# A change to a kernel

A Trainium2 kernel in raw Bass. Each change is traced through the code before it is run; then its result is given, and at the end why.

## The inputs

From the reference program:

~~~python
kernel_name = 'mk_conv_preact_d2_conv_nchw256_r2_f67811'
~~~

The reference program's inputs, by name, type and shape:

~~~text
x: float32 [2, 128, 128, 128]
L0_conv_qkv_w: float32 [384, 128]
L0_conv_qkv_b: float32 [384]
L0_conv_proj_w: float32 [128, 128]
L0_conv_proj_b: float32 [128]
L0_conv_bias_table: float32 [961, 8]
L1_conv_value_proj_w: float32 [128, 128]
L1_conv_value_proj_b: float32 [128]
L1_conv_offset_mask_w: float32 [216, 128]
L1_conv_offset_mask_b: float32 [216]
L1_conv_output_proj_w: float32 [128, 128]
L1_conv_output_proj_b: float32 [128]
~~~

## The kernel

This version passes the check below. Parts that the changes do not touch are left out, as marked.

~~~python
from contextlib import ExitStack
import concourse.bass as bass
from concourse import mybir
ALU = mybir.AluOpType
ACT = mybir.ActivationFunctionType
AX = mybir.AxisListType
F32 = mybir.dt.float32
BF16 = mybir.dt.bfloat16
I32 = mybir.dt.int32
U32 = mybir.dt.uint32
U16 = mybir.dt.uint16
B, C, H, W = 2, 128, 128, 128
PIX = H * W
P = 128
# ... lines 15 to 19 left out
PAIRS = B * (H // WS) * (W // WS) // 2
# ... lines 21 to 26 left out
SCALE = float(HD) ** -0.5
# ... lines 28 to 34 left out
CHUNK = 4 * W
KS = 3
K2 = KS * KS
G = 8
CG = C // G
OM = 3 * K2 * G
KG = K2 * G
TAPS = KS + 2
PAD = TAPS // 2
RING_S = 2
RING_F = 2
XP = W + 2 * PAD + 3
YP = H + 2 * PAD
COLS = 4
GROUPS = W // COLS
LAG = 1
RES_LAG = 2
HALVES = COLS // 2
TAP_W = TAPS * TAPS * G
RING = 8
AHEAD_V = RING - 1
INFO = 4
LEAD = 6
RING_O = 8
EPOCH = 4
EPOCHS = GROUPS // EPOCH
# ... lines 61 to 66 stand in the diff
    def __init__(self, q, half, epoch, place):
        self.q, self.half, self.epoch, self.place = q, half, epoch, place
    def on(self, d):
        to = self.place + d
        return Spot(self.q + d, self.half + to // 2 - self.place // 2, self.epoch + to // EPOCH - self.place // EPOCH,
                    to % RING_O)
    def epoch_slot(self):
        return self.place // EPOCH
    def has(self, d):
        return not isinstance(self.q, int) or 0 <= self.q + d < GROUPS
def first_spot(q):
    return Spot(q, q // 2, q // EPOCH, q % RING_O)
def start_counts(eng, sems):
    for s in sems:
        eng.sem_inc(s, 1)
def group_matrix(nc, pool, ctx, mat, ready):
    v = mat[:].rearrange("p (j i) -> p j i", i=4)
    nc.gpsimd.memset(mat[:], 0.25).then_inc(ready, 1)
    pool.wait_ge(ready, count(1))
    nc.gpsimd.affine_select(out=v, in_=v, compare_op=ALU.is_ge, fill=0.0, base=0,
                            pattern=[[-4, P // 4], [0, 4]], channel_multiplier=1).then_inc(ready, 1)
# ... lines 88 to 95 left out
def group_scales(nc, dve, moments, gst, gv, scale, shift, step, s0, part, p0, root, r0):
    nc.vector.tensor_copy(gst[:], moments).then_inc(step, 1)
    dve.wait_ge(step, count(s0 + 1))
    nc.vector.tensor_tensor(gv[:, 3:4], gst[:, 0:1], gst[:, 0:1], ALU.mult).then_inc(step, 1)
    dve.wait_ge(step, count(s0 + 2))
    nc.vector.tensor_tensor(gv[:, 2:3], gst[:, 1:2], gv[:, 3:4], ALU.subtract).then_inc(step, 1)
    dve.wait_ge(step, count(s0 + 3))
    nc.vector.tensor_scalar(gv[:, 0:1], gv[:, 2:3], GN_EPS, None, ALU.add).then_inc(part, 1)
    dve.wait_ge(root, count(r0 + 1))
    dve.wait_ge(part, count(p0 + 1))
    nc.vector.reciprocal(gv[:, 2:3], gv[:, 1:2]).then_inc(step, 1)
    dve.wait_ge(step, count(s0 + 4))
    nc.vector.tensor_tensor(gv[:, 3:4], gv[:, 2:3], gv[:, 2:3], ALU.mult).then_inc(step, 1)
    dve.wait_ge(step, count(s0 + 5))
    nc.vector.tensor_tensor(gv[:, 3:4], gv[:, 3:4], gv[:, 0:1], ALU.mult).then_inc(step, 1)
    dve.wait_ge(step, count(s0 + 6))
    nc.vector.tensor_scalar(gv[:, 3:4], gv[:, 3:4], -0.5, 1.5, ALU.mult, ALU.add).then_inc(step, 1)
    dve.wait_ge(step, count(s0 + 7))
    nc.vector.tensor_tensor(scale, gv[:, 2:3], gv[:, 3:4], ALU.mult).then_inc(step, 1)
    dve.wait_ge(step, count(s0 + 8))
    nc.vector.tensor_tensor(gv[:, 3:4], gst[:, 0:1], scale, ALU.mult).then_inc(step, 1)
    dve.wait_ge(step, count(s0 + 9))
    nc.vector.tensor_scalar(shift, gv[:, 3:4], -1.0, None, ALU.mult).then_inc(part, 1)
# ... lines 119 to 128 stand in the diff
            return ctx.enter_context(nc.sbuf_tensor(name, shape, dt))
        counted = []
        def sem(name):
            counted.append(ctx.enter_context(nc.semaphore(name)))
            return counted[-1]
        wqkv_sb = sb("wqkv_sb", [P, 3 * C])
        bqkv_sb = sb("bqkv_sb", [P, 3])
        bqn_sb = sb("bqn_sb", [P, 1])
        bv_sb = sb("bv_sb", [P, C])
        ident = sb("a_ident", [P, P])
        gmat = sb("a_gmat", [P, P])
        nbias = sb("nbias", [P, NH, 2, NT])
        stats_in = sb("a_stats_in", [P, 2, 2048])
        bn = sb("a_bn", [P, PIX // 512, 6])
        mv = sb("a_mv", [P, 2])
        ex = sb("a_ex", [P, 2])
        gst = sb("a_gst", [P, 2])
        gv = sb("a_gv", [P, 4])
        gn = sb("a_gn", [P, B, 2])
        gnp = sb("a_gnp", [P, 2])
        strips = sb("strips", [P, 2 * WS * W])
# ... lines 150 to 162 left out
        on = sb("on", [P, 4, 2, C])
        info_int = sb("info_int", [EPOCH * COLS, INFO, KG], I32)
        info = sb("info", [EPOCH * COLS, KG, INFO])
# ... lines 166 to 173 left out
        info_step = sem("info_step")
# ... lines 175 to 222 left out
        def token_rows(dram, p, w, half):
            strip = p // 4
            at = strip * (WS * W * C) + half * (NT // 2 // WS * W * C) + ((p % 4) * 2 + w) * (WS * C)
            return bass.AP(dram.tensor, dram.offset + at, [[W * C, NT // 2 // WS], [C, WS], [1, C]])
        @block.sync
        def _(sp):
            start_counts(sp, counted)
            for t, src in ((wqkv_sb, w_qkv), (bqkv_sb, b_qkv)):
                sp.dma_start(t[:], src).then_inc(weights_in, 16)
            sp.dma_start(bv_sb[:], bv_row.partition_broadcast(P)).then_inc(weights_in, 16)
            for xq in range(WS):
                src = bass.AP(rel_rev.tensor, rel_rev.offset + WS - 1 - xq, [[REL, NH * REL], [1, WS]])
                dst = rel_rows[xq].rearrange("(r k) -> r k", k=WS)
                sp.dma_start(dst, src).then_inc(rows_out, 16)
            for b in range(B):
                for n in range(NSTAT):
                    i = b * NSTAT + n
                    if i >= 2:
                        sp.wait_ge(st_used, count(i - 1))
                    sp.dma_start(stats_in[:, i % 2, :], x_chan[b][:, n * 2048:(n + 1) * 2048]) \
                      .then_inc(st_in[i % 2], 16)
            sp.wait_ge(rows_out, count(16 * WS))
            for yq in range(WS):
                half, row = yq // 8, yq % 8
                src = bass.AP(rel_rows.tensor, rel_rows.offset + (WS - 1 - yq) * WS,
                              [[NH * REL * WS, WS], [REL * WS, NH], [1, NT]])
                sp.dma_start(nbias[row * WS:(row + 1) * WS, :, half, :], src).then_inc(bias_in, 16)
            for n in range(6):
                if n >= 2:
# ... lines 252 to 258 stand in the diff
            sp.wait_ge(no_ready, count(1))
            def store_parts(p, par):
                sp.wait_ge(split_step, count(4 * p + 4))
                sp.sem_inc(sp_passed, 1)
                sp.wait_ge(stack_in, count(16 * 2 * len(TERMS) * (p - 1)))
                sp.dma_start(parts_dram[par], parts[:].rearrange("p a b n -> p (a b n)")).then_inc(parts_out, 16)
            def restack(p, par):
                sp.wait_ge(parts_out, count(16 * p + 16))
                sp.sem_inc(sp_passed, 1)
                sp.wait_ge(s_done, count(SLOTS * (p - 1)))
                for t, (tq, tk) in enumerate(TERMS):
                    for qk_i, part in ((0, tq), (1, tk)):
                        row = 3 * 2 * 2 * NT
                        src = bass.AP(parts_dram.tensor,
                                      parts_dram.offset + par * P * row + (part * 2 + qk_i) * 2 * NT,
                                      [[row, HD], [HD * row, NH], [1, 2 * NT]])
                        sp.dma_start(stack[t * HD:(t + 1) * HD, par, qk_i], src).then_inc(stack_in, 16)
            def store(p, w, par):
                sp.wait_ge(norm_done, count(2 * (2 * p + w) + 2))
                for half in range(2):
                    sp.dma_start(token_rows(attended, p, w, half), on[:, 2 * par + w, half, :]) \
                      .then_inc(y_out[par], 16)
            def pair(p, par, first=False, left=AHEAD):
                sp.dma_start(bass.AP(far_sums.tensor, far_sums.offset + p * (P * NOTHING), [[NOTHING, P], [1, NOTHING]]),
                             nothing[:]).then_inc(far_cleared, 16)
                if left == AHEAD:
# ... lines 285 to 287 left out
                    sp.dma_start(strips[:, bass.ds(((p + 6) % 8) * CHUNK, CHUNK)],
                                 bass.AP(x.tensor, x.offset + (q // 32) * (C * PIX) + (q % 32) * CHUNK,
# ... lines 290 to 312 left out
        def _(pool):
# ... lines 314 to 319 left out
            sample_info(nc, pool, info[:], info_int, info_step)
            def normalise(p, par):
                pool.wait_ge(chunk_in[par], count(16 * (p // 2 + 2)))
                pool.wait_ge(chunk_in[1 - par], count(16 * (p // 2 + 2 + par)))
                src = strips[:, bass.ds(((p // 4) % 2) * (WS * W) + (p % 4) * 2 * WS, (WS - 1) * W + 2 * WS)]
                src = bass.AP(src.tensor, src.offset, [src.ap[0], [W, WS], [WS, 2], [1, WS]])
                dst = xraw[:].rearrange("p (w r c) -> p r w c", w=2, r=WS)
                pool.wait_ge(xn_ready, count(p))
                pool.sem_inc(pool_passed, 1)
                nc.gpsimd.tensor_copy(dst, src).then_inc(win_copied, 1)
                nc.gpsimd.tensor_copy(gnp[:], gn[:, bass.ds(p // 32, 1), :]).then_inc(gnp_ready, 1)
                pool.wait_ge(win_copied, count(p + 1))
                pool.sem_inc(pool_passed, 1)
                pool.wait_ge(gnp_ready, count(p + 1))
                pool.sem_inc(pool_passed, 1)
                pool.wait_ge(v_done, count(p - 1))
                pool.sem_inc(pool_passed, 1)
                nc.gpsimd.tensor_scalar(xn[:, par, :], xraw[:], gnp[:, 0:1], gnp[:, 1:2],
                                        ALU.mult, ALU.add).then_inc(xn_ready, 1)
            def split(p):
# ... lines 340 to 342 left out
                pool.sem_inc(pool_passed, 1)
                nc.gpsimd.tensor_copy(parts[:, 0], qk[:]).then_inc(split_step, 1)
                pool.wait_ge(split_step, count(4 * p + 1))
                pool.sem_inc(pool_passed, 1)
                nc.gpsimd.tensor_tensor(rest[:], qk[:], parts[:, 0], ALU.subtract).then_inc(split_step, 1)
                pool.wait_ge(split_step, count(4 * p + 2))
                pool.sem_inc(pool_passed, 1)
                nc.gpsimd.tensor_copy(parts[:, 1], rest[:]).then_inc(split_step, 1)
                pool.wait_ge(split_step, count(4 * p + 3))
                pool.sem_inc(pool_passed, 1)
                nc.gpsimd.tensor_tensor(parts[:, 2], rest[:], parts[:, 1], ALU.subtract).then_inc(split_step, 1)
# ... lines 354 to 530 left out
        def _(dve):
            for b in range(B):
# ... lines 533 to 542 left out
                nc.vector.scalar_tensor_tensor(out=ex[:, 1:2], in0=mv[:, 0:1], scalar=mv[:, 0:1], in1=mv[:, 1:2],
                                               op0=ALU.mult, op1=ALU.add).then_inc(gn_step, 1)
# ... lines 545 to 549 left out
            nc.vector.tensor_scalar(nbias[:].rearrange("p h a k -> p (h a k)"),
                                    nbias[:].rearrange("p h a k -> p (h a k)"), -1.0, None,
                                    ALU.mult).then_inc(bias_neg, 1)
# ... lines 553 to 555 left out
            def read_v(p, par):
                dve.wait_ge(v_done, count(p + 1))
                dve.wait_ge(pv_done, count(4 * (p - 1)))
                nc.vector.tensor_tensor(va[:, par, :, :, 0:HD],
                                        qkv_ps[:].rearrange("p (n h c) -> p n h c", n=4, h=NH),
                                        bv_sb[:].rearrange("p (h c) -> p h c", h=NH).unsqueeze(1)
                                        .to_broadcast([P, 4, NH, HD]),
                                        ALU.add).then_inc(v_read, 1)
            def bias_max(p, n):
# ... lines 565 to 567 left out
                dve.sem_inc(dve_passed, 1)
                for half in range(2):
                    ins = nc.vector.tensor_tensor_reduce(
                        out=sbias[:, n % SBIAS, half, :], in0=s_ps[:, n % 2, half, :], in1=nbias[:, h, half, :],
                        scale=1.0, scalar=3.0e38, op0=ALU.add, op1=ALU.min,
# ... lines 573 to 578 left out
            def norm(win, w, par, k):
# ... lines 580 to 585 left out
                for half in range(2):
                    nc.vector.tensor_tensor(on[:, 2 * par + w, half, :].rearrange("p (h c) -> p h c", h=NH),
                                            x_view[:, half, :, 0:HD],
                                            rsum[:, half * NH:(half + 1) * NH].unsqueeze(2)
                                            .to_broadcast([P, NH, HD]), ALU.mult).then_inc(norm_done, 1)
# ... lines 591 to 614 left out
def deformable(nc, x, attended, w_proj, bproj_row, w_value, bv_row, w_om, bom_row, w_out, b_out, vals, off_out, info_out, far_sums, out):
    with ExitStack() as ctx:
        def sb(name, shape, dt=F32):
            return ctx.enter_context(nc.sbuf_tensor(name, shape, dt))
        counted = []
# ... lines 620 to 623 left out
        bproj_sb = sb("bproj_sb", [P, W])
# ... lines 625 to 637 left out
        gmat = sb("d_gmat", [P, P])
        ones = sb("ones", [P, 1], BF16)
        one_col = sb("one_col", [P, 3])
        x1 = sb("x1", [P, PIX])
        bn = sb("d_bn", [P, PIX // 512, 6])
        mv = sb("d_mv", [P, 2])
        ex = sb("d_ex", [P, 2])
        gst = sb("d_gst", [P, 2])
        gv = sb("d_gv", [P, 4])
        gn = sb("d_gn", [P, 2])
        xn = sb("d_xn", [P, 2, COLS, H])
        vring = sb("vring", [P, RING, TAPS * C])
        att = vring[:, 0:2, 0:COLS * C].rearrange("p s (r c) -> p s r c", c=C)
        vrow = vring[:, 2:4, 0:COLS * C].rearrange("p s (r c) -> p s r c", c=C)
        off = sb("off", [P, RING_O, COLS, KG, 3])
        hat = sb("hat", [P, 3, COLS, 2 * KG])
        size = sb("size", [P, COLS, 2 * KG])
        reach = sb("reach", [P, COLS, KG])
        keytab = sb("keytab", [P, KE], U16)
        keys = sb("keys", [P, RING_E, KE])
        top = sb("top", [P, 8])
# ... lines 659 to 665 stand in the diff
        rounds = sb("rounds", [1, RING_E], I32)
        mf = sb("mf", [P, RING_O, COLS, KG])
        my = sb("my", [P, 3, COLS, KG])
        tt = sb("tt", [P, 3, 3, COLS, KG])
        prod = sb("prod", [P, 2, TAPS, TAPS * C])
        zeros = prod[:, 0].rearrange("p t c -> p (t c)")[:, 0:YP * C // 16]
        ssum = sb("ssum", [P, RING_S, COLS * H])
        fsum = sb("fsum", [P, RING_F, COLS, C])
        scratch = prod[:, 1].rearrange("p t c -> p (t c)")[:, 0:KE].bitcast(I32)
        row_at = sb("row_at", [P, 1])
        first_at = sb("first_at", [P, EPOCHS, 2])
        sum_at = sb("sum_at", [P, B * EPOCHS])
        pos = sb("pos", [P, 2], I32)
        is_far = sb("is_far", [P, 1])
# ... lines 680 to 697 stand in the diff
        key_sum = sb("key_sum", [1, KI])
        key_left = sb("key_left", [1, KI], I32)
        om_ps = ctx.enter_context(nc.psum_tensor("om_ps", [P, 2, 512], F32))
        sum_ps = ctx.enter_context(nc.psum_tensor("sum_ps", [P, 2, COLS * H], F32))
        wt_ps = ctx.enter_context(nc.psum_tensor("wt_ps", [P, HALVES, 512], F32))
        out_ps = ctx.enter_context(nc.psum_tensor("out_ps", [P, COLS * H], F32))
        few_ps = ctx.enter_context(nc.psum_tensor("few_ps", [P, 512], F32))
        cnt_ps, a_ps = few_ps[:, 0:8], few_ps[:, 8:16]
        w_in = sem("w_in")
        pad_out = sem("pad_out")
        consts = sem("consts")
        ones_ready = sem("ones_ready")
        zeros_ready = sem("zeros_ready")
        d_id = sem("d_id")
        d_gm = sem("d_gm")
        x_in = sem("x_in")
        att_in = [sem("att_in0"), sem("att_in1")]
        a_done = sem("a_done")
        a_read = sem("a_read")
        b_added = sem("b_added")
        x1_ready = sem("x1_ready")
# ... lines 719 to 736 left out
        key_ready = sem("key_ready")
# ... lines 738 to 757 left out
        far_step = ctx.enter_context(nc.semaphore("far_step"))
        gathered = ctx.enter_context(nc.semaphore("gathered"))
        fetched = ctx.enter_context(nc.semaphore("fetched"))
        scattered = ctx.enter_context(nc.semaphore("scattered"))
# ... lines 762 to 766 left out
        cols = x1[:].rearrange("p (y x) -> p x y", x=W)
        NA = H // COLS
        LOADS = ((W + AHEAD_V + 1) // 2, (W + AHEAD_V) // 2)
        def at(dram, offset, dims):
            return bass.AP(dram.tensor, dram.offset + offset, dims)
# ... lines 772 to 784 left out
        def _(sp):
            start_counts(sp, counted)
            sp.sem_inc(off_stored, 16 * RING_O)
# ... lines 788 to 793 left out
            for col in (*range(PAD), *range(PAD + W, XP)):
                sp.dma_start(at(vals, col * YP * C, [[YP * C // 16, 16], [1, YP * C // 16]]),
                             zeros[0:16, :]).then_inc(pad_out, 16)
            for row in (0, PAD + H):
                sp.dma_start(at(vals, (PAD * YP + row) * C, [[YP * C, W], [1, PAD * C]]),
                             zeros[:, 0:PAD * C]).then_inc(pad_out, 16)
            NPAD = XP - W + 2
            sp.wait_ge(pad_out, count(16 * NPAD))
            with sp.Fori(0, B) as b:
# ... lines 803 to 806 left out
                with sp.Fori(0, NA // 2) as i:
                    for par in range(2):
                        a = b * NA + 2 * i + par
                        sp.wait_ge(a_done, count(a))
                        sp.sem_inc(sp_passed, 1)
                        sp.wait_ge(att_in[par], count(8 * (a - par)))
                        sp.sem_inc(sp_passed, 1)
                        sp.dma_start(att[:, par], at(attended, a * (COLS * W * C), [[C, P], [W * C, COLS], [1, C]])) \
                          .then_inc(att_in[par], 16)
                with sp.Fori(0, GROUPS // 2) as i:
                    for par in range(2):
                        v = b * GROUPS + 2 * i + par
                        sp.wait_ge(vrow_ready, count(v + 2))
                        sp.dma_start(at(vals, ((PAD + (2 * i + par) * COLS) * YP + PAD) * C,
                                        [[C, P], [YP * C, COLS], [1, C]]), vrow[:, par]).then_inc(vrow_out[par], 16)
                for par in range(2):
                    sp.wait_ge(vrow_out[par], count((b + 1) * (8 * GROUPS)))
                def load_column(n, slot, earlier):
                    sp.wait_ge(v_in[slot % 2], count(16 * earlier))
                    sp.sem_inc(sp_passed, 1)
                    sp.dma_start(vring[:, slot], at(vals, n * (YP * C), [[C, P], [1, TAPS * C]])) \
                      .then_inc(v_in[slot % 2], 16)
                def store_offsets(s):
                    n = b * GROUPS + s.q
                    sp.wait_ge(off_ready, count(n + 1))
                    sp.sem_inc(sp_passed, 1)
                    sp.wait_ge(far_done, count(b * EPOCHS + s.epoch + 1))
                    sp.sem_inc(sp_passed, 1)
                    sp.wait_ge(off_stored, count(16 * (n + RING_O)))
                    sp.dma_start(at(off_out[s.epoch_slot()], s.place % EPOCH * (KI * 3), [[KE * 3, P], [1, KI * 3]]),
                                 off[:, s.place].rearrange("p r k t -> p (r k t)")).then_inc(off_stored, 16)
                def load_far(s):
                    par = s.place % 2
                    sp.wait_ge(far_done, count(b * EPOCHS + s.epoch + 1 + RING_E))
                    sp.sem_inc(sp_passed, 1)
                    sp.wait_ge(t_done, count(b * GROUPS + s.q + 1))
                    sp.wait_ge(f_in[par], count(16 * (b * (GROUPS // 2) + s.half)))
                    sp.sem_inc(sp_passed, 1)
                    sp.dma_start(fsum[:, par], at(far_sums, (b * GROUPS + s.q) * (COLS * H * C),
                                                               [[C, P], [H * C, COLS], [1, C]])).then_inc(f_in[par], 16)
# ... lines 847 to 850 left out
                def columns(s):
                    for r in range(COLS):
                        n = COLS * s.q + r
                        sp.wait_ge(prod_ready, count(2 * (b * W + n)))
# ... lines 855 to 867 left out
        def _(pool):
# ... lines 869 to 875 left out
            n_const = 0
            one = [[1, 1]]
            for dst, pattern, base, mult in (
                    (keytab[:], [[1, KE]], 1, 0),
                    (row_at[:], one, 0, KE),
                    (sum_at[:], [[EPOCH * COLS * H * G, B * EPOCHS]], 0, G),
                    (first_at[:, :, 0], [[EPOCH * COLS, EPOCHS]], 0, 0),
                    (first_at[:, :, 1], [[0, EPOCHS]], 0, 1)):
                src = scratch[0:dst.shape[0], 0:dst.shape[1]]
                nc.gpsimd.iota(src, pattern=pattern, base=base, channel_multiplier=mult).then_inc(consts, 1)
                pool.wait_ge(consts, count(n_const + 1))
                nc.gpsimd.tensor_copy(dst, src).then_inc(consts, 1)
                pool.wait_ge(consts, count(n_const + 2))
                n_const += 2
            pool.wait_ge(w_in, count(16 * 8))
            nc.gpsimd.memset(bom_rows[:], 0.0).then_inc(bias_split, 1)
            nc.gpsimd.memset(bom_ones[:], 0.0).then_inc(bias_split, 1)
            nc.gpsimd.memset(no_col[:], 0.0).then_inc(bias_split, 1)
            nc.gpsimd.tensor_copy(bom_hi[:], bom_sb[:]).then_inc(bias_split, 1)
            pool.wait_ge(bias_split, count(4))
            nc.gpsimd.tensor_tensor(bom_sb[:], bom_sb[:], bom_hi[:], ALU.subtract).then_inc(bias_split, 1)
            pool.wait_ge(bias_split, count(5))
            nc.gpsimd.tensor_copy(bom_mid[:], bom_sb[:]).then_inc(bias_split, 1)
            pool.wait_ge(bias_split, count(6))
            nc.gpsimd.tensor_tensor(bom_lo[:], bom_sb[:], bom_mid[:], ALU.subtract).then_inc(bias_split, 1)
            pool.wait_ge(bias_split, count(7))
            for n, part in enumerate((bom_hi, bom_mid, bom_lo)):
# ... lines 903 to 908 stand in the diff
                pool.sem_inc(pool_passed, 1)
                with pool.Fori(0, NA) as i:
# ... lines 911 to 917 stand in the diff
                def settle():
                    pool.wait_ge(far_step, steps[0])
                def then(ins):
                    step(ins)
                    settle()
# ... lines 923 to 972 stand in the diff
                        then(nc.gpsimd.tensor_copy(some_keys[:], keys[:, slot, bass.ds(u * KI, KI)]))
                        then(nc.gpsimd.tensor_scalar(rest[:], some_keys[:], least[:, slot:slot + 1], None, ALU.is_lt))
                        then(nc.gpsimd.tensor_tensor(some_keys[:], some_keys[:], rest[:], ALU.mult))
                        then(nc.gpsimd.tensor_reduce(key_sum[:], some_keys[:], AX.C, ALU.add))
                        then(nc.gpsimd.tensor_copy(key_left[:], key_sum[:]))
                        with pool.Fori(0, KI) as j:
                            left = pool.value_load(key_left[0:1, bass.ds(j, 1)], min_val=0, max_val=P * KE)
                            with pool.If(left > 0):
                                restart()
                                then(nc.gpsimd.tensor_copy(is_far[:], some_keys[:, bass.ds(j, 1)]))
                                then(nc.gpsimd.tensor_scalar(idxf[:], is_far[:], 1.0, 1.0, ALU.max, ALU.subtract))
# ... lines 984 to 990 stand in the diff
                        pool.wait_ge(cnt_ready, count(b * EPOCHS + e + 1))
                        pool.sem_inc(pool_passed, 1)
                        n_rounds = pool.value_load(rounds[0:1, slot:slot + 1], min_val=0, max_val=8)
# ... lines 994 to 1006 stand in the diff
            pe.wait_ge(w_in, count(16 * 8))
            pe.wait_ge(d_id, count(2))
            pe.wait_ge(d_gm, count(3))
            pe.wait_ge(ones_ready, count(4))
            pe.wait_ge(bias_split, count(13))
            for ahead in (a_done, v_done):
                pe.sem_inc(ahead, 1)
            pe.sem_inc(sum_done, 2 * 2)
            pe.sem_inc(t_done, RING_F)
            with pe.Fori(0, B) as b:
                with pe.Fori(0, NA // 2) as i:
                    for par in range(2):
                        a = b * NA + 2 * i + par
                        pe.wait_ge(att_in[par], count(8 * (a - par) + 16))
                        pe.wait_ge(a_read, count(a))
                        for r in range(COLS):
                            mm = nc.tensor.matmul(sum_ps[:, par, r * W:(r + 1) * W], att[:, par, r, :], wproj_sb[:],
                                                  start=True, stop=True)
                        mm.then_inc(a_done, 1)
                pe.wait_ge(g_step, count(3 * b + 3))
# ... lines 1027 to 1036 left out
                def offsets(q, par):
# ... lines 1038 to 1040 left out
                    for half in range(HALVES):
                        nc.tensor.matmul(om_ps[:, half, 0:2 * OM].rearrange("p (r o) -> p r o", r=2), bom_ones[:],
                                         bom_rows[:].unsqueeze(1).to_broadcast([P, 2, OM]), start=True, stop=False)
# ... lines 1044 to 1047 left out
                def weights(q, half):
                    n = b * GROUPS + q
                    pe.wait_ge(tt_ready, count(n + 1))
                    if not isinstance(q, int) or q > 0:
                        pe.wait_ge(prod_ready, count(2 * (b * W + COLS * q + 2 * half + 2 - COLS)))
                    nc.tensor.matmul(wt_ps[:, half, 0:2 * TAP_W], bom_ones[:], no_col[:].to_broadcast([P, 2 * TAP_W]),
                                     start=True, stop=False)
                    acc = wt_ps[:, half, 0:2 * TAP_W].rearrange("p (r a k) -> p r a k", r=2, a=TAPS)
                    for jx in range(3):
                        for jy in range(3):
                            mm = nc.tensor.matmul(acc[:, :, jx:jx + KS, jy * G:(jy + KS) * G], ident[:],
# ... lines 1059 to 1062 left out
                def count_far(epoch):
                    n = b * EPOCHS + epoch
# ... lines 1065 to 1068 left out
                def taps(q, par, r):
                    n = b * W + q * COLS + r
                    if r == 0:
                        pe.wait_ge(ssum_ready, count(b * GROUPS + q))
                    for piece, (first, last) in enumerate(tap_pieces(par, r)):
                        pe.wait_ge(prod_ready, count(2 * n + piece + 1))
                        for dx in range(first, last):
                            for dy in range(TAPS):
                                mm = nc.tensor.matmul(sum_ps[:, par, r * H:(r + 1) * H],
                                                      prod[:, r % 2, dx, dy * C:(dy + 1) * C], ident[:],
                                                      start=(r + dx + dy == 0), stop=False, is_transpose=True)
                        mm.then_inc(sum_done, 1)
                def turn(s):
                    par = s.place % 2
                    pe.wait_ge(f_in[par], count(16 * (b * (GROUPS // 2) + s.half + 1)))
                    for r in range(COLS):
                        mm = nc.tensor.matmul(sum_ps[:, par, r * H:(r + 1) * H], fsum[:, s.place % RING_F, r, :], ident[:],
# ... lines 1086 to 1118 left out
        def _(act):
            act.wait_ge(ones_ready, count(4))
            act.sem_inc(ssum_ready, 1)
            with act.Fori(0, B) as b:
# ... lines 1123 to 1125 left out
                with act.Fori(0, GROUPS // 2) as i:
                    for par in range(2):
                        v = b * GROUPS + 2 * i + par
                        act.wait_ge(v_done, count(v))
                        nc.scalar.activation(xn[:, par], cols[:, bass.ds((2 * i + par) * COLS, COLS), :],
                                             ACT.Identity, bias=gn[:, 1:2], scale=gn[:, 0:1]).then_inc(vn_ready, 1)
                act.wait_ge(v_done, count((b + 1) * GROUPS + 1))
                def normalise(q, par, older):
                    act.wait_ge(om_done, count(older))
                    src = cols[:, q * COLS:(q + 1) * COLS, :] if isinstance(q, int) else \
                        cols[:, bass.ds(q * COLS, COLS), :]
# ... lines 1137 to 1142 left out
                def read_offsets(s):
# ... lines 1144 to 1146 left out
                    act.sem_inc(act_passed, 1)
# ... lines 1148 to 1188 left out
        def _(dve):
            dve.wait_ge(w_in, count(16 * 8))
            for ahead in (a_read, vrow_ready):
                dve.sem_inc(ahead, 1)
            NORM, STEPS = 9, 1
            with dve.Fori(0, B) as b:
                with dve.Fori(0, NA // 2) as i:
                    for par in range(2):
# ... lines 1197 to 1200 left out
                        rows = x1[:, bass.ds(ai * (COLS * W), COLS * W)]
                        nc.vector.tensor_tensor(rows, sum_ps[:, par], rows, ALU.add).then_inc(a_read, 1)
                        dve.wait_ge(a_read, count(a + 2))
                        nc.vector.bn_stats(bn[:, bass.ds(ai, 1), :].rearrange("p a b -> p (a b)"), rows) \
                          .then_inc(x1_ready, 1)
                dve.wait_ge(x1_ready, count(NA * (b + 1)))
                dve.sem_inc(dve_passed, 1)
# ... lines 1208 to 1210 left out
                nc.vector.scalar_tensor_tensor(out=ex[:, 1:2], in0=mv[:, 0:1], scalar=mv[:, 0:1], in1=mv[:, 1:2],
                                               op0=ALU.mult, op1=ALU.add).then_inc(g_step, 1)
# ... lines 1213 to 1215 left out
                with dve.Fori(0, GROUPS // 2) as i:
                    for par in range(2):
# ... lines 1218 to 1220 left out
                        nc.vector.tensor_tensor(vrow[:, par], sum_ps[:, par].rearrange("p (r c) -> p r c", c=C),
                                                bvalue_sb[:].unsqueeze(1).to_broadcast([P, COLS, C]),
                                                ALU.add).then_inc(vrow_ready, 1)
                def find_far(s):
# ... lines 1225 to 1227 left out
                    if u == 0:
                        dve.wait_ge(far_done, count(b * EPOCHS + s.epoch + 1))
                    nc.vector.tensor_tensor(reach[:], size[:, :, 0:KG], size[:, :, KG:], ALU.max).then_inc(det_step, 1)
                    dve.wait_ge(det_step, count(3 * n + 1))
                    nc.vector.scalar_tensor_tensor(out=mf[:, s.place], in0=reach[:], scalar=1.0,
                                                   in1=off[:, s.place, :, :, 2],
                                                   op0=ALU.is_le, op1=ALU.mult).then_inc(det_step, 1)
                    nc.vector.scalar_tensor_tensor(
                        out=keys[:, s.epoch_slot(), u * KI:(u + 1) * KI].rearrange("p (r k) -> p r k", k=KG),
                        in0=reach[:], scalar=1.0,
                        in1=keytab[:, u * KI:(u + 1) * KI].rearrange("p (r k) -> p r k", k=KG),
                        op0=ALU.is_gt, op1=ALU.mult).then_inc(det_step, 1)
                def flags(s):
                    n, slot = b * EPOCHS + s.epoch, s.epoch_slot()
                    dve.wait_ge(det_step, count(3 * (b * GROUPS + s.q) + 3))
                    dve.sem_inc(dve_passed, 1)
                    nc.vector.max(top[:], keys[:, slot]).then_inc(top_ready, 1)
                    dve.wait_ge(top_ready, count(n + 1))
                    dve.wait_ge(cnt_done, count(n))
                    nc.vector.tensor_scalar(flag[:], top[:], 0.5, None, ALU.is_gt).then_inc(flag_ready, 1)
                    nc.vector.tensor_scalar(far[:, slot], top[:], 0.5, None, ALU.is_gt).then_inc(key_ready, 1)
# ... lines 1249 to 1256 stand in the diff
                    dve.wait_ge(cnt_done, count(n + 1))
                    nc.vector.tensor_scalar(some[:], cnt_ps[0:1, 0:8], 0.5, None, ALU.is_gt).then_inc(cnt_step, 1)
                    dve.wait_ge(cnt_step, count(2 * n + 1))
                    nc.vector.tensor_reduce(total[:], some[:], AX.X, ALU.add).then_inc(cnt_step, 1)
                    dve.wait_ge(cnt_step, count(2 * n + 2))
                    dve.wait_ge(key_ready, count(5 * n + 5))
                    nc.vector.tensor_copy(rounds[:, slot:slot + 1], total[:]).then_inc(cnt_ready, 1)
                def tap_terms(s):
                    n = b * GROUPS + s.q
                    c = b * (NORM + STEPS * GROUPS) + NORM + STEPS * s.q
                    dve.wait_ge(hat_ready, count(3 * n + 3))
                    dve.wait_ge(det_step, count(3 * n + 2))
                    nc.vector.tensor_tensor(my[:], hat[:, :, :, KG:], mf[:, s.place].unsqueeze(1)
                                            .to_broadcast([P, 3, COLS, KG]), ALU.mult).then_inc(coef_step, 1)
                    dve.wait_ge(coef_step, count(c + 1))
                    dve.wait_ge(wt_ready, count(2 * n))
                    for jx in range(3):
                        ins = nc.vector.tensor_tensor(tt[:, jx], hat[:, jx, :, 0:KG].unsqueeze(1)
                                                      .to_broadcast([P, 3, COLS, KG]), my[:], ALU.mult)
                    ins.then_inc(tt_ready, 1)
                def products(q, par, r):
                    slot, half = (COLS * par + r) % RING, r // 2
                    n = b * W + q * COLS + r
# ... lines 1280 to 1283 left out
                    for piece, (first, last) in enumerate(tap_pieces(par, r)):
                        dve.wait_ge(sum_done, count(2 * n + (1 if last <= held else 2)))
                        at, wide = (slot + first) % RING, last - first
                        nc.vector.tensor_tensor(
                            prod[:, r % 2, first:last].rearrange("p a (t c) -> p (a t) c", c=CG),
                            vring[:, at:at + wide].rearrange("p a (t c) -> p (a t) c", c=CG),
                            wt_ps[:, half, (r % 2) * TAP_W + first * TAPS * G:(r % 2) * TAP_W + last * TAPS * G]
                            .unsqueeze(2).to_broadcast([P, wide * TAPS * G, CG]), ALU.mult).then_inc(prod_ready, 1)
                def result(q):
                    n = b * GROUPS + q
                    dve.wait_ge(out_done, count(n + 1))
                    dst = cols[:, q * COLS:(q + 1) * COLS, :] if isinstance(q, int) else \
                        cols[:, bass.ds(q * COLS, COLS), :]
                    nc.vector.scalar_tensor_tensor(out=dst, in0=out_ps[:].rearrange("p (r y) -> p r y", y=H),
                                                   scalar=bout_sb[:, 0:1], in1=dst, op0=ALU.add,
                                                   op1=ALU.add).then_inc(res_ready, 1)
# ... lines 1300 to 1326 left out
def program(nc, x, w_qkv, b_qkv, bv, rel, w_proj, b_proj, w_value, b_value, w_om, b_om, w_out, b_out, out):
    attended = nc.dram_tensor("attended", (B, H, W, C), F32, kind="Internal").ap()
    rel_rows = nc.dram_tensor("rel_rows", (WS, NH * REL * WS), F32, kind="Internal").ap()
    parts_dram = nc.dram_tensor("parts_dram", (2, P, 3 * 2 * 2 * NT), BF16, kind="Internal").ap()
    vals = nc.dram_tensor("vals", (XP, YP, C), F32, kind="Internal").ap()
    off_out = [nc.dram_tensor(f"off_out{n}", (P * KE, 3), F32, kind="Internal").ap() for n in range(RING_E)]
    info_out = nc.dram_tensor("info_out", (KE, INFO), F32, kind="Internal").ap()
    far_sums = nc.dram_tensor("far_sums", (B * PIX * G, CG), F32, kind="Internal").ap()
    attention(nc, x, w_qkv, b_qkv, bv, rel, attended, rel_rows, parts_dram, info_out, far_sums)
    deformable(nc, x, attended, w_proj, b_proj, w_value, b_value, w_om, b_om, w_out, b_out, vals,
               off_out, info_out, far_sums, out)
_OUT = ((B, C, H, W), "float32")
def kernel(x, L0_conv_qkv_w, L0_conv_qkv_b, L0_conv_proj_w, L0_conv_proj_b, L0_conv_bias_table,
# ... lines 1340 to 1346 left out
    g, ky, kx = np.meshgrid(np.arange(G), np.arange(KS), np.arange(KS), indexing="ij")
# ... lines 1348 to 1366 left out
    ins = {n: nc.dram_tensor(n, a.shape, F32, kind="ExternalInput").ap() for n, a in arrays.items()}
# ... lines 1368 to 1371 left out
~~~

## The check

Each version is built for the chip and then run in the instruction-level simulator with its race detector on. The run must end, and the outputs must be finite and agree with the reference within bounds. A version can fail by a data race, a semaphore race, a deadlock, NaN or inf, wrong values, a read of memory that it has not written, or a refusal by the build. The simulator fills memory that was never written with NaN and refuses most reads of bytes that still belong to an earlier tile.

## Change 1, to the kernel above

~~~diff
--- before.py
+++ after.py
@@ -61,6 +61,8 @@
 RING_E = 2
 KI = COLS * KG
 KE = EPOCH * KI
+HALF_UP = float(3 << 22)
+PAIR = C + CG
 def count(n):
     return max(n, 0) + 1 if isinstance(n, int) else n + 1
 class Spot:
@@ -119,10 +121,13 @@
 def sample_info(nc, pool, table, scratch, done):
     same, col = [0, KS], [1, KS]
     for i, (pattern, base, mult) in enumerate((([col, same, [0, G]], -1, 1), ([same, col, [0, G]], -1, 0),
-                                               ([same, same, [1, G]], 0, 0), ([same, same, [1, G]], 0, H * G))):
+                                               ([same, same, [1, G]], (PAD * YP + PAD) * G, 0),
+                                               ([same, same, [1, G]], 0, H * G))):
         nc.gpsimd.iota(scratch[:, i, :], pattern=pattern, base=base, channel_multiplier=mult).then_inc(done, 1)
     pool.wait_ge(done, count(INFO))
     nc.gpsimd.tensor_copy(table.rearrange("p j i -> p i j"), scratch[:]).then_inc(done, 1)
+    pool.wait_ge(done, count(INFO + 1))
+    nc.gpsimd.tensor_scalar(table[:, :, 0:2], table[:, :, 0:2], -0.5, None, ALU.add).then_inc(done, 1)
 def attention(nc, x, w_qkv, b_qkv, bv_row, rel_rev, attended, rel_rows, parts_dram, info_out, far_sums):
     with ExitStack() as ctx:
         def sb(name, shape, dt=F32):
@@ -252,7 +257,7 @@
                     sp.wait_ge(chunk_in[n % 2], count(16 * (n // 2)))
                 sp.dma_start(strips[:, n * CHUNK:(n + 1) * CHUNK],
                              x_chan[0][:, n * CHUNK:(n + 1) * CHUNK]).then_inc(chunk_in[n % 2], 16)
-            sp.wait_ge(info_step, count(INFO + 1))
+            sp.wait_ge(info_step, count(INFO + 2))
             sp.dma_start(info_out.rearrange("(p j) i -> p (j i)", j=KG), info[:].rearrange("p j i -> p (j i)")) \
               .then_inc(info_stored, 16)
             sp.wait_ge(info_stored, count(16))
@@ -659,7 +664,7 @@
         flag = sb("flag", [P, 8], BF16)
         far = sb("far", [P, RING_E, 8])
         at8 = sb("at8", [P, 8])
-        far_at = sb("far_at", [P, RING_E, 2, 8], I32)
+        far_at = sb("far_at", [P, RING_E, 2, 9], I32)
         least = sb("least", [P, RING_E])
         some = sb("some", [1, 8])
         total = sb("total", [1, 1])
@@ -680,18 +685,18 @@
         o_sel = sb("o_sel", [P, 3])
         i_sel = sb("i_sel", [P, INFO])
         loc = sb("loc", [P, 2])
-        loci = sb("loci", [P, 2], I32)
         low = sb("low", [P, 2])
-        gap = sb("gap", [P, 2])
-        side = sb("side", [P, 2, 2])
+        side = sb("side", [P, 3, 2])
+        first_e = sb("first_e", [P, 2])
+        sum_e = sb("sum_e", [P, 1])
         wm = sb("wm", [P, 1])
         wy = sb("wy", [P, 2])
         w4 = sb("w4", [P, 2, 2])
         idxf = sb("idxf", [P, 1])
         idx = sb("idx", [P, 1], I32)
-        gath = sb("gath", [P, 2, 2, CG])
+        gath = sb("gath", [P, 2, PAIR])
+        gsum = sb("gsum", [P, 2, 2, CG])
         gval = sb("gval", [P, CG])
-        sidxf = sb("sidxf", [P, 1])
         sidx = sb("sidx", [P, 1], I32)
         some_keys = sb("some_keys", [P, KI])
         rest = sb("d_rest", [P, KI])
@@ -903,6 +908,8 @@
                 nc.gpsimd.tensor_copy(bom_rows[32 * n:32 * n + 1, :], part[32 * n:32 * n + 1, :]).then_inc(bias_split, 1)
                 nc.gpsimd.memset(bom_ones[32 * n:32 * n + 1, :], 1.0).then_inc(bias_split, 1)
                 pool.wait_ge(bias_split, count(9 + 2 * n))
+            nc.gpsimd.memset(far_at[:].rearrange("p e i n -> p (e i n)"), 0).then_inc(consts, 1)
+            pool.wait_ge(consts, count(n_const + 1))
             pool.sem_inc(far_done, RING_E)
             with pool.Fori(0, B) as b:
                 pool.wait_ge(x_in, count(64 * (b + 1)))
@@ -911,7 +918,7 @@
                     rows = x1[:, bass.ds(i * (COLS * W), COLS * W)].rearrange("p (r w) -> p r w", w=W)
                     nc.gpsimd.tensor_tensor(rows, rows, bproj_sb[:].unsqueeze(1).to_broadcast([P, COLS, W]),
                                             ALU.add).then_inc(b_added, 1)
-                steps = [0]
+                steps, off_now = [0], [None]
                 def step(ins):
                     steps[0] += 1
                     ins.then_inc(far_step, 1)
@@ -923,50 +930,52 @@
                 def restart():
                     steps[0] = 0
                     pool.sem_clear(far_step)
-                    for s in (gathered, fetched, scattered):
-                        pool.dma_reset(range(s.num, s.num + 1))
-                        pool.sem_clear(s)
                 def gather(dst, src, index, signal, offset=0):
                     pool.indirect_dma_start(out=dst, out_offset=None, in_=src,
                                             in_offset=bass.IndirectOffsetOnAxis(ap=index.bitcast(U32), axis=0),
                                             element_offset=offset).then_inc(signal, 16)
                 table = vals.rearrange("x y (g c) -> (x y g) c", c=CG)
-                def far_round(e, slot):
+                def clear(s):
+                    pool.dma_reset(range(s.num, s.num + 1))
+                    pool.sem_clear(s)
+                def look_up():
                     gather(i_sel[:], info_out, pos[:, 0:1], fetched)
-                    gather(o_sel[:], off_out[slot], pos[:, 1:2], fetched)
+                    gather(o_sel[:], off_now[0], pos[:, 1:2], fetched)
+                def epoch_base(e):
+                    step(nc.gpsimd.tensor_copy(first_e[:].unsqueeze(1), first_at[:, bass.ds(e, 1), :]))
+                    then(nc.gpsimd.tensor_copy(sum_e[:], sum_at[:, bass.ds(b * EPOCHS + e, 1)]))
+                def far_round(flagged, look_ahead):
                     pool.wait_ge(fetched, 32)
-                    step(nc.gpsimd.tensor_tensor(wm[:], o_sel[:, 2:3], is_far[:], ALU.mult))
+                    clear(fetched)
+                    step(nc.gpsimd.tensor_tensor(wm[:], o_sel[:, 2:3], flagged, ALU.mult))
                     then(nc.gpsimd.tensor_tensor(loc[:], o_sel[:, 0:2], i_sel[:, 0:2], ALU.add))
-                    then(nc.gpsimd.tensor_tensor(loc[:].unsqueeze(1), loc[:].unsqueeze(1),
-                                                 first_at[:, bass.ds(e, 1), :], ALU.add))
-                    then(nc.gpsimd.tensor_scalar(loc[:], loc[:], -1.0, float(W), ALU.max, ALU.min))
-                    then(nc.gpsimd.tensor_copy(loci[:], loc[:]))
-                    then(nc.gpsimd.tensor_copy(low[:], loci[:]))
-                    then(nc.gpsimd.tensor_tensor(gap[:], low[:], loc[:], ALU.subtract))
-                    then(nc.gpsimd.tensor_scalar(gap[:], gap[:], 0.0, None, ALU.is_gt))
-                    then(nc.gpsimd.tensor_tensor(low[:], low[:], gap[:], ALU.subtract))
-                    then(nc.gpsimd.tensor_scalar(idxf[:], low[:, 0:1], float(YP), low[:, 1:2], ALU.mult, ALU.add))
-                    then(nc.gpsimd.tensor_scalar(idxf[:], idxf[:], float(G), i_sel[:, 2:3], ALU.mult, ALU.add))
-                    step(nc.gpsimd.tensor_tensor(sidxf[:], i_sel[:, 3:4], sum_at[:, bass.ds(b * EPOCHS + e, 1)], ALU.add))
-                    then(nc.gpsimd.tensor_scalar(idx[:], idxf[:], float((PAD * YP + PAD) * G), None, ALU.add))
-                    step(nc.gpsimd.tensor_copy(sidx[:], sidxf[:]))
+                    then(nc.gpsimd.tensor_tensor(loc[:], loc[:], first_e[:], ALU.add))
+                    then(nc.gpsimd.tensor_scalar(loc[:], loc[:], -1.5, W - 0.5, ALU.max, ALU.min))
+                    then(nc.gpsimd.tensor_scalar(low[:], loc[:], HALF_UP, HALF_UP, ALU.add, ALU.subtract))
+                    then(nc.gpsimd.tensor_scalar(idxf[:], low[:, 0:1], float(YP * G), i_sel[:, 2:3], ALU.mult, ALU.add))
+                    step(nc.gpsimd.tensor_scalar(sidx[:], i_sel[:, 3:4], sum_e[:, 0:1], None, ALU.add))
+                    then(nc.gpsimd.tensor_scalar(idx[:], low[:, 1:2], float(G), idxf[:, 0:1], ALU.mult, ALU.add))
                     for dx in range(2):
-                        for dy in range(2):
-                            gather(gath[:, dx, dy, :], table, idx[:], gathered, (dx * YP + dy) * C)
-                    then(nc.gpsimd.tensor_tensor(side[:, 1], loc[:], low[:], ALU.subtract))
-                    then(nc.gpsimd.tensor_scalar(side[:, 0], side[:, 1], -1.0, 1.0, ALU.mult, ALU.add))
-                    then(nc.gpsimd.tensor_scalar(wy[:], side[:, :, 1], wm[:, 0:1], None, ALU.mult))
-                    then(nc.gpsimd.tensor_tensor(w4[:], side[:, :, 0].unsqueeze(2).to_broadcast([P, 2, 2]),
+                        gather(gath[:, dx, :], table, idx[:], gathered, dx * YP * C)
+                    then(nc.gpsimd.tensor_tensor(side[:, 2], loc[:], low[:], ALU.subtract))
+                    step(nc.gpsimd.tensor_scalar(side[:, 1], side[:, 2], 0.5, None, ALU.add))
+                    then(nc.gpsimd.tensor_scalar(side[:, 0], side[:, 2], -1.0, 0.5, ALU.mult, ALU.add))
+                    then(nc.gpsimd.tensor_scalar(wy[:], side[:, 0:2, 1], wm[:, 0:1], None, ALU.mult))
+                    then(nc.gpsimd.tensor_tensor(w4[:], side[:, 0:2, 0].unsqueeze(2).to_broadcast([P, 2, 2]),
                                                  wy[:].unsqueeze(1).to_broadcast([P, 2, 2]), ALU.mult))
-                    pool.wait_ge(gathered, 64)
-                    then(nc.gpsimd.tensor_tensor(gath[:], gath[:], w4[:].unsqueeze(3).to_broadcast([P, 2, 2, CG]),
+                    look_ahead()
+                    pool.wait_ge(gathered, 32)
+                    clear(gathered)
+                    corners = bass.AP(gath[:].tensor, gath[:].offset, [gath[:].ap[0], [PAIR, 2], [C, 2], [1, CG]])
+                    then(nc.gpsimd.tensor_tensor(gsum[:], corners, w4[:].unsqueeze(3).to_broadcast([P, 2, 2, CG]),
                                                  ALU.mult))
-                    then(nc.gpsimd.tensor_tensor(gath[:, 0], gath[:, 0], gath[:, 1], ALU.add))
-                    then(nc.gpsimd.tensor_tensor(gval[:], gath[:, 0, 0], gath[:, 0, 1], ALU.add))
+                    then(nc.gpsimd.tensor_tensor(gsum[:, 0], gsum[:, 0], gsum[:, 1], ALU.add))
+                    pool.wait_ge(scattered, 16)
+                    clear(scattered)
+                    then(nc.gpsimd.tensor_tensor(gval[:], gsum[:, 0, 0], gsum[:, 0, 1], ALU.add))
                     pool.indirect_dma_start(out=far_sums,
                                             out_offset=bass.IndirectOffsetOnAxis(ap=sidx[:].bitcast(U32), axis=0),
                                             in_=gval[:], in_offset=None, compute_op=ALU.add).then_inc(scattered, 16)
-                    pool.wait_ge(scattered, 16)
                 def far_rest(e, slot):
                     with pool.Fori(0, EPOCH) as u:
                         restart()
@@ -984,7 +993,8 @@
                                 step(nc.gpsimd.tensor_scalar(is_far[:], is_far[:], 0.5, None, ALU.is_gt))
                                 step(nc.gpsimd.tensor_copy(pos[:, 0:1], idxf[:]))
                                 then(nc.gpsimd.tensor_scalar(pos[:, 1:2], idxf[:], row_at[:, 0:1], None, ALU.add))
-                                far_round(e, slot)
+                                look_up()
+                                far_round(is_far[:], lambda: None)
                 with pool.Fori(0, EPOCHS // RING_E) as i:
                     for slot in range(RING_E):
                         e = RING_E * i + slot
@@ -994,13 +1004,24 @@
                         with pool.If(n_rounds > 0):
                             pool.wait_ge(off_stored, count(16 * (b * GROUPS + EPOCH * (e + 1) + RING_O)))
                             pool.sem_inc(pool_passed, 1)
+                            off_now[0] = off_out[slot]
+                            restart()
+                            epoch_base(e)
+                            then(nc.gpsimd.tensor_copy(pos[:], far_at[:, slot, :, 0]))
+                            look_up()
+                            pool.sem_inc(scattered, 16)
                             with pool.Fori(0, n_rounds) as t:
                                 restart()
-                                step(nc.gpsimd.tensor_copy(is_far[:], far[:, slot, bass.ds(t, 1)]))
-                                then(nc.gpsimd.tensor_copy(pos[:].unsqueeze(2), far_at[:, slot, :, bass.ds(t, 1)]))
-                                far_round(e, slot)
+                                def look_ahead():
+                                    then(nc.gpsimd.tensor_copy(pos[:].unsqueeze(2), far_at[:, slot, :, bass.ds(t + 1, 1)]))
+                                    look_up()
+                                far_round(far[:, slot, bass.ds(t, 1)], look_ahead)
+                            pool.wait_ge(fetched, 32)
+                            clear(fetched)
                             with pool.If(n_rounds > 7):
                                 far_rest(e, slot)
+                            pool.wait_ge(scattered, 16)
+                            clear(scattered)
                         pool.sem_inc(far_done, 1)
         @block.tensor
         def _(pe):
@@ -1249,8 +1270,8 @@
                     nc.vector.tensor_copy(least[:, slot:slot + 1], top[:, 7:8]).then_inc(key_ready, 1)
                     nc.vector.tensor_scalar(at8[:], top[:], 1.0, 1.0, ALU.max, ALU.subtract).then_inc(key_ready, 1)
                     dve.wait_ge(key_ready, count(5 * n + 3))
-                    nc.vector.tensor_copy(far_at[:, slot, 0], at8[:]).then_inc(key_ready, 1)
-                    nc.vector.tensor_scalar(far_at[:, slot, 1], at8[:], row_at[:, 0:1], None, ALU.add) \
+                    nc.vector.tensor_copy(far_at[:, slot, 0, 0:8], at8[:]).then_inc(key_ready, 1)
+                    nc.vector.tensor_scalar(far_at[:, slot, 1, 0:8], at8[:], row_at[:, 0:1], None, ALU.add) \
                       .then_inc(key_ready, 1)
                 def read_counts(s):
                     n, slot = b * EPOCHS + s.epoch, s.epoch_slot()
~~~

### Trace

1. The diff in order.
- Constants: `HALF_UP` = 12582912, `PAIR` = 144.
- `sample_info`: base `(PAD * YP + PAD) * G` in column 2, and an in-place -0.5 on columns 0:2; the `info_step` wait becomes INFO + 2.
- `far_at` grows to 9 columns. `loci`, `gap` and `sidxf` go. `side` becomes [P,3,2]; `first_e`, `sum_e` and `gsum` are new; `gath` is [P,2,144].
- Pool memsets `far_at`, with one more `consts` increment.
- `restart` clears only `far_step`; `clear(s)` handles `gathered`, `fetched` and `scattered` singly.
- `far_round` uses rounding arithmetic, two wide gathers, a look-ahead, and a scatter wait moved into the next round.
- Callers seed `scattered` with 16, look up ahead and drain at the end. DVE writes `far_at[..., 0:8]`.

2. `sample_info`. Four iotas and the copy make five increments; `pool.wait_ge(done, count(INFO + 1))` covers the copy before the in-place add. The sixth matches the `count(INFO + 2)` that sync waits for before storing the table. No row leaves early.

3. Does the memset of `far_at` race with DVE? The five constant entries leave `n_const` = 10, so the wait is for the eleventh increment, 12 with the start count. `pool.sem_inc(far_done, RING_E)` follows. DVE at epoch 0, u = 0 waits `far_done` >= 2, while the start count alone gives 1. DVE therefore writes after the memset. Columns 0:8 are rewritten each epoch and column 8 stays 0.

4. Look-ahead bounds. With `n_rounds` = 8, trips t = 0, 3 and 7 read columns 1, 4 and 8. Column 8 is zero in both rows, so the last gathers fetch row 0 of `info_out` and `off_out[slot]`, both stored. With `n_rounds` = 1, t = 0 reads column 1, which is written by DVE under the `cnt_ready` wait.

5. Count `fetched`. The seed `look_up` gives 32; round 0 waits 32 and clears; the look-ahead makes it 32 again. After the last round one pair remains, and `pool.wait_ge(fetched, 32)` with `clear(fetched)` consumes it. `far_rest` then issues and consumes its own pair per flagged column. No clear of `fetched` meets an increment in flight.

6. Count `scattered` and `gathered`. Seed 16, wait 16, clear, scatter adds 16. Every round starts with one outstanding 16. Entering `far_rest` leaves 16 whether or not any column is taken. The final wait and clear return it to 0 before `far_done` rises. `gathered` takes two DMAs, 32, and is cleared after that wait. The first DMA after each clear starts on a zeroed semaphore. The sequencer's 16 on `scattered` is waited for and cleared before the DMA uses it.

7. `far_step`. The pre-loop restart is followed by 1, 2, 3 steps, with `then` settling all. Each trip restarts at 0, and the preceding `far_round` ends with a settled `gval`. `look_ahead` adds one step at trace time inside the same sequence. In `far_rest` every taken branch begins with its own restart. The constants agree with the run count.

8. Are lookup buffers overwritten early? `pos` is rewritten after `fetched` reached 32, so its gathers are done. The new gathers overwrite `i_sel` and `o_sel`; the readers `wm`, `loc`, `idxf` and `sidx` are settled by the `then` on `idx`. `loc` and `low` are only Pool temporaries. `gath` is refilled in the next round after the settled `gsum`. `gval` is rewritten after the scatter wait. These close.

9. Is `sidx` overwritten under a live scatter? `step(nc.gpsimd.tensor_scalar(sidx[:], ...))` in round t+1 comes before `pool.wait_ge(scattered, 16)` for round t. The scatter uses `sidx` as its offset operand. The Trainium skill's DMA page says SWDGE descriptors, which hold the addresses, are computed by GpSimd's Q7 cores, and SDMA engines consume descriptors afterwards. The indices are thus consumed by Pool. Between scatter and overwrite stand `wm` and `loc` with a completion wait. The skill's GPSIMD page says an instruction completes only when all eight cores are done, and each core takes its instructions in order. Cores 0 and 1 therefore finished generating descriptors before `loc` could complete. The payload `gval` has its own wait. On this model the overwrite is ordered; a detector that holds the index bytes until DMA completion would object.

10. Rounding. Coordinates carry -0.5, and adding then subtracting 1.5·2^23 rounds to an integer in fp32. For true 5.25, loc = 4.75, low = 5, weights 0.75 and 0.25. For true 4, loc = 3.5, tie to 4, fraction 0. For true 5, loc = 4.5, tie to 4, fraction 1: corner 5 alone, correct. Clamp -1.5 ties to -2 with full weight on -1, a zero pad. Clamp 127.5 ties to 128, also a pad.

11. Indices. low = -2 maps to padded coordinate 0, covered by PAD = 2; 128 maps to 130, with neighbour 131 inside XP = 135 and YP = 132. idx = (x·132 + y)·8 + base + g; values stay under 2^24. `sidx` stays below 262144, so float to I32 is exact.

12. Wide gather. Each index reads 144 floats from idx·16; element 128 is the same group at y+1, and 128 + 16 = 144. For y = 130 the span ends inside y = 131. Padding columns and rows are stored before use. `corners` steps 144, 128, 1, with its last element 144 + 128 + 15 = 287 of 288. `table` rows have 16 elements, so index scaling stays 16; whether the builder insists on matching widths is not printed.

13. Shapes. `side[:, 0:2, 0]` gives two x weights and `wy` two y weights, matching `corners` order. `far[:, slot, bass.ds(t, 1)]` is F32 [P,1] SBUF. `epoch_base` pairs [P,1,2] with [P,1,2]. All GpSimd operands are SBUF. `first_e` and `sum_e` are written and settled before the first round and stay valid through `far_rest`.

14. Weighing: counts, bounds and numerics all close. The riskiest new access is the early write of `sidx`, closed by the completion wait at `then(...loc...)` after Pool-side index use. Residual doubt lies there, as a possible data race, and in the 144-wide gather. The forecast is a pass.

Verdict before the run: it passes the check (chance of passing: 62 in 100).

### Result

The version failed with a data race.

~~~text
RaceCondition: Single-core race (core 0)
WRITE(sidx) without proper synchronization with prior op READ(sidx) that updates scattered to 16, but this WRITE only waited on scattered >= 0 since its last clear or decrement (16 increments before that are not counted).
Prior Instruction I-7120 :  PL DMACopy out=[dt.float32@far_sums_set:[[16, 262144], [1, 16]]] in=[dt.float32@gval_set:[[16, 128], [1, 16]], dt.uint32@sidx_set:[[1, 128], [1, 1]], R[Pool_last_index_7118]] queue=qPoolDynamic mode=Copy oob_is_err=True cce_op=AluOpType.add single_packet=False ant_dge_precooked=False  update:S[scattered]+=16
Current Instruction I-7074 :  PL TensorScalarPtr wait:S[far_step]>=6 out=[dt.int32@sidx_set:[[1, 128], [1, 1]]] in=[dt.float32@i_sel_set+3:[[4, 128], [1, 1]], dt.float32@sum_e_set:[[1, 128], [1, 1]]] op0=AluOpType.add reverse0=False op1=AluOpType.bypass reverse1=False apply_transpose=False is_tensor_scalar_addr=False is_scalar_tensor_tensor=False is_tensor_tensor_scan=False negate_second_output=False  update:S[far_step]++1
~~~

## Trying a fix

Step 9 names this pair but wrongly closes it: I-7074 writes `sidx` after `far_step` >= 6, while scatter I-7120 still reads it and only `scattered` reports that. The write must follow that wait; a private `sidxf` saves the index before the look-ahead replaces `i_sel`.

~~~diff
--- before.py
+++ after.py
@@ -698,4 +698,5 @@
         gsum = sb("gsum", [P, 2, 2, CG])
         gval = sb("gval", [P, CG])
+        sidxf = sb("sidxf", [P, 1])
         sidx = sb("sidx", [P, 1], I32)
         some_keys = sb("some_keys", [P, KI])
@@ -954,5 +955,5 @@
                     then(nc.gpsimd.tensor_scalar(low[:], loc[:], HALF_UP, HALF_UP, ALU.add, ALU.subtract))
                     then(nc.gpsimd.tensor_scalar(idxf[:], low[:, 0:1], float(YP * G), i_sel[:, 2:3], ALU.mult, ALU.add))
-                    step(nc.gpsimd.tensor_scalar(sidx[:], i_sel[:, 3:4], sum_e[:, 0:1], None, ALU.add))
+                    step(nc.gpsimd.tensor_scalar(sidxf[:], i_sel[:, 3:4], sum_e[:, 0:1], None, ALU.add))
                     then(nc.gpsimd.tensor_scalar(idx[:], low[:, 1:2], float(G), idxf[:, 0:1], ALU.mult, ALU.add))
                     for dx in range(2):
@@ -973,4 +974,5 @@
                     pool.wait_ge(scattered, 16)
                     clear(scattered)
+                    step(nc.gpsimd.tensor_copy(sidx[:], sidxf[:]))
                     then(nc.gpsimd.tensor_tensor(gval[:], gsum[:, 0, 0], gsum[:, 0, 1], ALU.add))
                     pool.indirect_dma_start(out=far_sums,
~~~

The copy into `sidx` now follows the wait for 16 on `scattered`, as `gval` does, and `then` on `gval` settles both before the next scatter. `sidxf` is read only by Pool and settled before `i_sel` is replaced. The extra step is counted at trace time, and `sidxf` holds four bytes per partition. The remaining risk is a second fault behind the first, in the clears beside other flying DMAs or the wide gather; a pass is more likely. Chance of passing: 82 in 100.

The patched version passed the check.

The run confirms that the copy from `sidxf`, placed after `clear(scattered)`, closes the fault and that no second one shows in the check; the patched version was not run on a chip. It cures the fault. The deferred wait stays where change 1 put it, after the `gsum` ops. The price is one more Pool operation per round and the return of `sidxf`, which the change had removed.

## Why change 1 failed

The message shows a case of this rule: for the checker, a wait on compute steps does not end a DMA's operand reads, that of its index included, unless those steps themselves came after the DMA was known complete. Before change 1 the wait on the scatter came straight after its issue, ahead of any later write to the index or the payload.

Harm on a chip is unclear. The Trainium skill's DMA page has Q7 cores compute the descriptors, and completed Pool ops stand between.

The trace in hindsight. Step 9 went wrong. It closed the place by an argument about Q7 order, although it ended with the note that "a detector that holds the index bytes until DMA completion would object". That argument assumed that the index is dead once descriptors exist and that the race detector shares this model.

The printed code held the evidence. After the change the only signal of the scatter is `.then_inc(scattered, 16)`, and waits on compute steps do not stand in for it unless those steps themselves came after the DMA was known complete. The skill's DMA page names the completion semaphore as the ordering an author has.

Step 14 repeats the error, calling the completion wait on `loc` a closing line and forecasting a pass. Step 8 is right for `gval`, whose wait stands before it. The counts of steps 5, 6 and 7 hold, but balanced counts on `scattered` said nothing about where the wait stood.

To carry over. When a wait on an indirect DMA is deferred into the next round, list every operand of that DMA, the index tile as well as the payload, and check that the first rewrite of each comes after the moved wait. For the detector, waits on later compute steps of the issuing queue do not count unless those steps themselves came after the DMA was known complete.
